# A change to a kernel

A Trainium2 kernel in Tile. Each change is traced through the code before it is run; then its result is given, and at the end why.

## The reference

~~~python
import numpy as np
import jax
import jax.numpy as jnp
def _softmax(x, axis=-1):
    return jax.nn.softmax(x, axis=axis)
def _gelu(x):
    return jax.nn.gelu(x, approximate=True)
def _silu(x):
    return jax.nn.silu(x)
def _sigmoid(x):
    return jax.nn.sigmoid(x)
def _layernorm(x, axis=-1, eps=1e-05):
    m = jnp.mean(x, axis=axis, keepdims=True)
    v = jnp.var(x, axis=axis, keepdims=True)
    return (x - m) / jnp.sqrt(v + eps)
def _scatter_add(tgt, idx, src, axis=0):
    return tgt.at[idx].add(src)
def _segment_sum(src, seg, n):
    return jax.ops.segment_sum(src, seg, n)
kernel_name = 'mk_seq_preln_d1_jaxref_r8_61decb'
def setup_inputs(seed: int=0):
    np.random.seed(seed)
    _w = jnp.asarray
    def _L0_attn_setup():
        import jax, jax.numpy as jnp
        import numpy as np
        import math
        NH, NKV, D = (32, 8, 128)
        def _alibi_slopes(n):
            cp2 = 2 ** math.floor(math.log2(n))
            base = 2.0 ** (-8.0 / cp2)
            slopes = base ** np.arange(1, cp2 + 1, dtype=np.float32)
            if cp2 != n:
                extra_base = 2.0 ** (-4.0 / cp2)
                extra = extra_base ** np.arange(1, 1 + 2 * (n - cp2), 2, dtype=np.float32)
                slopes = np.concatenate([slopes, extra])
            return slopes.astype(np.float32)
        key = jax.random.key(seed)
        k1, k2, k3 = jax.random.split(key, 3)
        B, S, H = (4, 128, 512)
        qkv_out = NH * D + 2 * NKV * D
        return {'hidden_states': jax.random.normal(k1, (B, S, H), jnp.float32) * 0.02, 'w_qkv': jax.random.normal(k2, (H, qkv_out), jnp.float32) * 0.02, 'w_o': jax.random.normal(k3, (NH * D, H), jnp.float32) * 0.02}
    _L0_attn_in = _L0_attn_setup()
    def _L0_ffn_setup():
        import jax, jax.numpy as jnp
        import numpy as np
        IN_F = 512
        OUT_F = 512
        N_CLUSTERS = 64
        THRESHOLD = 0.01
        TEMPERATURE = 0.1
        BATCH, SEQ = (4, 256)
        key = jax.random.key(seed)
        k1, k2, k3, k4, k5 = jax.random.split(key, 5)
        s = 1.0 / np.sqrt(IN_F)
        return {'input': jax.random.normal(k1, (BATCH, SEQ, IN_F), dtype=jnp.float32), 'weight': jax.random.normal(k2, (OUT_F, IN_F), dtype=jnp.float32) * s, 'bias': jax.random.uniform(k3, (OUT_F,), dtype=jnp.float32, minval=-s, maxval=s), 'centroids': jax.random.normal(k4, (N_CLUSTERS, IN_F), dtype=jnp.float32) * s, 'assignments': jax.random.randint(k5, (OUT_F,), 0, N_CLUSTERS, dtype=jnp.int32)}
    _L0_ffn_in = _L0_ffn_setup()
    _d = {'L0_attn_hidden_states': _L0_attn_in['hidden_states'], 'L0_attn_w_qkv': _L0_attn_in['w_qkv'], 'L0_attn_w_o': _L0_attn_in['w_o'], 'L0_ffn_weight': _L0_ffn_in['weight'], 'L0_ffn_bias': _L0_ffn_in['bias'], 'L0_ffn_centroids': _L0_ffn_in['centroids'], 'L0_ffn_assignments': _L0_ffn_in['assignments']}
    _x0 = _d['L0_attn_hidden_states']
    _d['L0_attn_hidden_states'] = jax.random.normal(jax.random.fold_in(jax.random.key(seed), 1), (8, 256, 512), dtype=_x0.dtype)
    del _x0
    return _d
def reference(L0_attn_hidden_states, L0_attn_w_qkv, L0_attn_w_o, L0_ffn_weight, L0_ffn_bias, L0_ffn_centroids, L0_ffn_assignments):
    def _L0_attn_ref(hidden_states, w_qkv, w_o):
        import jax, jax.numpy as jnp
        import numpy as np
        import math
        NH, NKV, D = (32, 8, 128)
        def _alibi_slopes(n):
            cp2 = 2 ** math.floor(math.log2(n))
            base = 2.0 ** (-8.0 / cp2)
            slopes = base ** np.arange(1, cp2 + 1, dtype=np.float32)
            if cp2 != n:
                extra_base = 2.0 ** (-4.0 / cp2)
                extra = extra_base ** np.arange(1, 1 + 2 * (n - cp2), 2, dtype=np.float32)
                slopes = np.concatenate([slopes, extra])
            return slopes.astype(np.float32)
        B, S, H = hidden_states.shape
        G = NH // NKV
        scale = D ** (-0.5)
        qkv = hidden_states @ w_qkv
        q = qkv[..., :NH * D].reshape(B, S, NKV, G, D)
        k = qkv[..., NH * D:NH * D + NKV * D].reshape(B, S, NKV, D)
        v = qkv[..., NH * D + NKV * D:].reshape(B, S, NKV, D)
        scores = jnp.einsum('bqhgd,bkhd->bhgqk', q, k) * scale
        slopes = jnp.asarray(_alibi_slopes(NH)).reshape(NKV, G)
        pos = jnp.arange(S)
        rel = pos[:, None] - pos[None, :]
        sqrt_dist = jnp.sqrt(jnp.maximum(rel, 0).astype(jnp.float32))
        bias = -slopes[:, :, None, None] * sqrt_dist
        bias = jnp.where(rel[None, None] >= 0, bias, -jnp.inf)
        attn = jax.nn.softmax(scores + bias[None], axis=-1)
        out = jnp.einsum('bhgqk,bkhd->bqhgd', attn, v).reshape(B, S, NH * D)
        return out @ w_o
    def _L0_ffn_ref(input, weight, bias, centroids, assignments):
        import jax, jax.numpy as jnp
        import numpy as np
        IN_F = 512
        OUT_F = 512
        N_CLUSTERS = 64
        THRESHOLD = 0.01
        TEMPERATURE = 0.1
        BATCH, SEQ = (4, 256)
        shape = input.shape
        x = input.reshape(-1, shape[-1])
        dots = jax.nn.softmax(x @ centroids.T / TEMPERATURE, axis=-1)
        hits = dots > THRESHOLD
        query_sel = jnp.any(hits, axis=1)
        cluster_sel = jnp.any(hits, axis=0)
        row_sel = cluster_sel[assignments]
        dense = x @ weight.T + bias
        out = jnp.where(query_sel[:, None] & row_sel[None, :], dense, jnp.zeros((), dense.dtype))
        return out.reshape(*shape[:-1], -1)
    x = L0_attn_hidden_states
    x = x + _L0_attn_ref(_layernorm(x, axis=-1), L0_attn_w_qkv, L0_attn_w_o)
    x = x + _L0_ffn_ref(_layernorm(x, axis=-1), L0_ffn_weight, L0_ffn_bias, L0_ffn_centroids, L0_ffn_assignments)
    return x
_drawn_inputs = setup_inputs
def setup_inputs(seed=0):
    import zlib
    import numpy as np
    out = dict(_drawn_inputs(seed))
    spreads = {}
    factors = {'L0_ffn_bias': 3.354}
    for name, (base, spread) in spreads.items():
        noise = np.random.default_rng([zlib.crc32(name.encode()), seed]).standard_normal(out[name].shape)
        drawn = base * np.exp(spread * noise) if base else spread * noise
        out[name] = jnp.asarray(drawn.astype(out[name].dtype))
    for name, factor in factors.items():
        out[name] = (out[name] * factor).astype(out[name].dtype)
    return out
~~~

## The kernel

This version passes the check below. Parts that the changes do not touch are left out, as marked.

~~~python
import math
from contextlib import ExitStack
import numpy as np
import concourse.bass as bass
import concourse.bacc as bacc
import concourse.tile as tile
from concourse import mybir
from concourse.bass import ts
from concourse.bass_utils import run_bass_kernel_spmd
from concourse.masks import make_identity
from concourse._compat import with_exitstack
F32 = mybir.dt.float32
I32 = mybir.dt.int32
AF = mybir.ActivationFunctionType
ALU = mybir.AluOpType
AX = mybir.AxisListType
PSUM = bass.MemoryType.PSUM
B, S, H = 8, 256, 512
NH, NKV, D = 32, 8, 128
G = NH // NKV
NCL = 64
P = 128
NC_H = H // P
PT_TOK = 2 * S
NPAIR = B // 2
TPP = PT_TOK // P
NT = B * S // P
EPS = 1e-5
THRESHOLD = 0.01
TEMPERATURE = 0.1
MASKED = 3.0e38
X2_BUFS = 8
Q = P // 2
DQ = 5 * Q
def alibi_slopes(n):
    base = 2.0 ** (-8.0 / n)
    return [float(s) for s in base ** np.arange(1, n + 1, dtype=np.float32)]
def sqrt_distances():
    r = np.arange(P // 2)
    quarter = lambda *n: np.concatenate([r + i * (P // 2) for i in n])
    def block(k, q):
        k, q = k[:, None], q[None, :]
        return np.where(q >= k, np.sqrt(np.maximum(q - k, 0).astype(np.float32)), np.float32(MASKED))
    own = block(r, r)
    d = np.concatenate([block(quarter(0, 1), quarter(1, 3, 2)), np.concatenate([own, own]),
                        block(quarter(3, 2), quarter(3))], axis=1)
    return np.ascontiguousarray(d.astype(np.float32))
# ... lines 48 to 60 left out
):
    nc = tc.nc
    xf = x.flatten_outer_dims()
    of = out.flatten_outer_dims()
    slopes = alibi_slopes(NH)
    ctx.enter_context(tc.manual_schedule())
    const = ctx.enter_context(tc.tile_pool(name="const", bufs=1))
    wpool = ctx.enter_context(tc.tile_pool(name="w", bufs=1))
    work = ctx.enter_context(tc.tile_pool(name="work", bufs=1))
    small = ctx.enter_context(tc.tile_pool(name="small", bufs=4))
    dram = ctx.enter_context(tc.tile_pool(name="dram", bufs=4, space=bass.MemoryType.DRAM))
    p_acc = ctx.enter_context(tc.tile_pool(name="p_acc", bufs=3, space=PSUM))
    p_long = ctx.enter_context(tc.tile_pool(name="p_long", bufs=1, space=PSUM))
    p_sc = ctx.enter_context(tc.tile_pool(name="p_sc", bufs=2, space=PSUM))
    p_tp = ctx.enter_context(tc.tile_pool(name="p_tp", bufs=1, space=PSUM))
    x2_hbm = [dram.tile([PT_TOK, H], F32, tag=f"x2_hbm{p}", name=f"x2_hbm{p}", bufs=1) for p in range(NPAIR - 2)]
    y_hbm = [dram.tile([PT_TOK, H], F32, tag=f"y_hbm{p}", name=f"y_hbm{p}", bufs=1) for p in range(NPAIR - 2)]
    alibi_hbm = [dram.tile([P, G * DQ], F32, tag=f"al_hbm{kv}", name=f"al_hbm{kv}", bufs=1) for kv in range(NKV)]
    sub = ALU.subtract
    gp, ve = nc.gpsimd.tensor_tensor, nc.vector.tensor_tensor
    def a_side(raw, s1, s2, s4):
        return dict(A11=raw[0], A12=raw[1], A21=raw[2], A22=raw[3], S1=s1, S2=s2, S3=raw[2], S4=s4)
    def b_side(raw, t1, t2, t4):
        return dict(B11=raw[0], B12=raw[1], B21=raw[2], B22=raw[3], T1=t1, T2=t2, T3=raw[1], T4=t4)
    def a_sums(tt, a, which="S1 S2 S3 S4"):
        for s in which.split():
            if callable(a[s]):
                a[s] = a[s]()
            if s == "S1":
                tt(a["S1"], a["A21"], a["A22"], ALU.add)
            elif s == "S2":
                tt(a["S2"], a["S1"], a["A11"], sub)
            elif s == "S3":
                tt(a["S3"], a["A11"], a["A21"], sub)
            else:
                tt(a["S4"], a["A12"], a["S2"], sub)
    def b_sums(tt, b, which="T1 T2 T3 T4"):
        for s in which.split():
            if callable(b[s]):
                b[s] = b[s]()
            if s == "T1":
                tt(b["T1"], b["B12"], b["B11"], sub)
            elif s == "T2":
                tt(b["T2"], b["B22"], b["T1"], sub)
            elif s == "T3":
                tt(b["T3"], b["B22"], b["B12"], sub)
            else:
                tt(b["T4"], b["B21"], b["T2"], sub)
    FACTORS = {1: ("A11", "B11"), 2: ("A12", "B21"), 3: ("S4", "B22"), 4: ("A22", "T4"),
               5: ("S1", "T1"), 6: ("S2", "T2"), 7: ("S3", "T3")}
    def strassen(name, tag, a, b, pairs, c, n):
        ps = {}
        def product(i, bank, first):
            mms = pairs(a[FACTORS[i][0]], b[FACTORS[i][1]])
            for j, (cols, lhsT, rhs) in enumerate(mms):
                nc.tensor.matmul(bank[:, cols], lhsT=lhsT, rhs=rhs, start=first and j == 0,
                                 stop=j == len(mms) - 1, skip_group_check=True)
        def like(bank, x):
            return bank[:, :n] if len(x.shape) == 2 else bank[:, :n].rearrange("p (e t) -> p e t", e=x.shape[1])
        def step(i):
            if i in (1, "5p") or i == 5 and 5 not in ps:
                at = 1 if i == 1 else 5
                pool, t = (p_long, tag) if i == 1 else (p_acc, "acc")
                ps[at] = pool.tile([P, 512], F32, tag=t, name=f"ps_{name}{'ac'[at == 5]}")
# ... lines 125 to 130 left out
            elif i == 2:
                bank = p_acc.tile([P, 512], F32, tag="acc", name=f"ps_{name}b")
# ... lines 133 to 140 left out
    x2 = {}
    def load_x2(t):
        x2[t] = work.tile([P, H], F32, tag="x2", name=f"x2_{t}", bufs=X2_BUFS)
        nc.sync.dma_start(x2[t], xf[ts(t, P), :])
    xn_sb = {}
    wv, wk, wq, wo = {}, {}, {}, {}
    HH = H // 2
    def load_wv(p, half, behind=None):
        w = wpool.tile([P, NC_H, 512], F32, tag="wv", name="wv")
        if behind is not None:
            nc.gpsimd.tensor_copy(w[:, 0, :1], behind[:, 0, :1])
        nc.sync.dma_start(
            w, w_qkv[:, (NH + NKV) * D + half * 512 : (NH + NKV) * D + (half + 1) * 512]
            .rearrange("(c p) n -> p c n", p=P))
        wv[p, half] = [w[:, 2 * k : 2 * k + 2, ts(m, HH)] for m in range(2) for k in range(2)]
    def load_w_ffn():
        w = wpool.tile([P, NC_H, H + NCL], F32, tag="wv", name="w_ffn")
        nc.sync.dma_start(w[:, :, :H], w_ffn_t.rearrange("(c p) n -> p c n", p=P))
        nc.sync.dma_start(w[:, :, H:], centroids_t.rearrange("(c p) n -> p c n", p=P))
        return w
    def load_wk(p, j, between=None):
        w = wpool.tile([P, NC_H, 2 * D], F32, tag="wk", name="wk")
        src = w_qkv[:, (NH + 2 * j) * D : (NH + 2 * j + 2) * D].rearrange("(c p) n -> p c n", p=P)
        if between is None:
            nc.sync.dma_start(w, src)
        else:
            nc.sync.dma_start(w[:, :, :D], src[:, :, :D])
            between()
            nc.sync.dma_start(w[:, :, D:], src[:, :, D:])
        wk[p, j] = [w[:, 2 * k : 2 * k + 2, ts(m, D)] for m in range(2) for k in range(2)]
    def sum_weights(tt, blocks, at, n, which="S1 S2 S3 S4"):
        s = wpool.tile([P, 3, 2, n], F32, tag="e_t", name="e_t")
        blocks[at] = a_side(blocks[at], *(s[:, j] for j in range(3)))
        a_sums(tt, blocks[at], which)
    def load_wq(g):
        kv = g % NKV
        w = wpool.tile([P, NC_H, G * D], F32, tag="wq", name="wq", bufs=2)
        nc.sync.dma_start(
            w, w_qkv[:, kv * G * D : (kv + 1) * G * D].rearrange("(c p) n -> p c n", p=P))
        v = w.rearrange("p (k c) (e m d) -> p k c e m d", k=2, e=2, m=2)
        s = [lambda n=n, b=b: wpool.tile([P, 2, 2, D], F32, tag=f"wq_{n}", name=f"wq_{n}", bufs=b)
             for n, b in (("s1", 2), ("s2", 1), ("s4", 1))]
        wq[g] = a_side([v[:, k, :, :, m, :] for m in range(2) for k in range(2)], *s)
    def load_wo(g):
        kv = g % NKV
        w = wpool.tile([P, 2, 2, 2, HH], F32, tag="wo", name="wo", bufs=2)
        nc.sync.dma_start(
            w.rearrange("p e k n c -> p (e k) (n c)"),
            w_o[kv * G * D : (kv + 1) * G * D, :].rearrange("(h p) n -> p h n", p=P))
        t = [lambda n=n, b=b: wpool.tile([P, 2, HH], F32, tag=f"wo_{n}", name=f"wo_{n}", bufs=b)
             for n, b in (("t1", 2), ("t2", 1), ("t4", 1))]
        wo[g] = b_side([w[:, :, k, n, :] for k in range(2) for n in range(2)], *t)
# ... lines 193 to 195 left out
    eps = const.tile([P, 1], F32, name="eps")
    nc.gpsimd.memset(eps, EPS)
    ones = const.tile([P, P], F32, name="ones")
    nc.gpsimd.memset(ones, 1.0)
    ident = const.tile([P, P], F32, name="ident")
    make_identity(nc, ident)
    dist_sb = const.tile([P, DQ], F32, name="dist_sb")
    nc.gpsimd.dma_start(dist_sb, dist)
    prob_max = const.tile([P, NCL], F32, name="prob_max")
    nc.vector.memset(prob_max, 0.0)
    bias_bc = const.tile([P, H], F32, name="bias_bc")
    def norm_stats(*tiles):
        n = len(tiles)
        mv = small.tile([P, 2, 2], F32, tag="mv", name="mv", bufs=2)[:, :n]
        for j, t in enumerate(tiles):
            stats = small.tile([P, 6], F32, tag="stats", name=f"stats_{t}")
            nc.vector.bn_stats(stats, x2[t])
            nc.vector.bn_aggr(mv[:, j], stats)
        return mv, tiles
    def norm_root(found):
        mv, tiles = found
        rstd = small.tile([P, 2], F32, tag="rstd", name="rstd", bufs=2)[:, : len(tiles)]
        nc.scalar.activation(rstd, mv[:, :, 1], AF.Sqrt, bias=eps)
        return mv, tiles, rstd
    def norm_scale(found):
        mv, tiles, rstd = found
        nc.vector.reciprocal(rstd, rstd)
        shift = small.tile([P, 2], F32, tag="shift", name="shift", bufs=2)[:, : len(tiles)]
        nc.vector.scalar_tensor_tensor(shift, mv[:, :, 0], -1.0, rstd, ALU.mult, ALU.mult)
        return tiles, rstd, shift
    def norm_write(found, tags=("xn", "xn"), by_vector=False):
        tiles, rstd, shift = found
        for j, t in enumerate(tiles):
            xn = xn_sb[t] = work.tile([P, H], F32, tag=tags[j], name=f"xn_{t}", bufs=2)
            if by_vector:
                nc.vector.tensor_scalar(xn, x2[t], rstd[:, j : j + 1], shift[:, j : j + 1], ALU.mult, ALU.add)
                continue
            nc.scalar.activation(xn, x2[t], AF.Identity, bias=shift[:, j : j + 1], scale=rstd[:, j : j + 1])
    def normalise(found, tags=("xn", "xn")):
        norm_write(norm_scale(norm_root(found)), tags)
    def transpose_into(dst, xn, t, tp=None, copy=nc.scalar.copy):
        if tp is None:
            tp = p_tp.tile([P, 512], F32, tag="tp", name=f"tpx_{t}")
        for c in range(NC_H):
            nc.tensor.transpose(tp[:, ts(c, P)], xn[:, ts(c, P)], ident)
        copy(dst, tp.rearrange("p (c q) -> p c q", c=NC_H))
    xT = {}
    xB = {}
    def norm_tile(p, i, **kw):
        if i == 0:
            xT[p] = work.tile([P, NC_H, PT_TOK], F32, tag="xT", name="xT", bufs=2)
        t = p * TPP + i
        transpose_into(xT[p][:, :, ts(i, P)], xn_sb[t], t, **kw)
    def sum_x(p, which):
        if p in xB:
            b_sums(ve, xB[p], which)
            return
        s = work.tile([P, 3, 2, S], F32, tag="xT_t", name="xT_t")
        xB[p] = b_side([xT[p][:, 2 * k : 2 * k + 2, ts(n, S)] for k in range(2) for n in range(2)],
                       *(s[:, j] for j in range(3)))
        b_sums(ve, xB[p], which)
    kT_sb, qT_sb, v_sb = {}, {}, {}
    def project_v(p, half, i):
        if i == 0:
            v_sb[p, half] = work.tile([P, TPP, 512], F32, tag="v", name="v", bufs=2)
        v = v_sb[p, half]
        return strassen("v", "aw", wv[p, half], xB[p],
                        lambda w, x: [(slice(0, HH), x[:, c, ts(i, P)], w[:, c, :]) for c in range(2)],
                        [v[:, n * 2 + i, ts(m, HH)] for m in range(2) for n in range(2)], HH)
    def project_k(p, j):
        kT = kT_sb[p, j] = work.tile([P, 2, PT_TOK], F32, tag="kT", name="kT", bufs=2)
        return strassen("k", "aw", wk[p, j], xB[p],
                        lambda w, x: [(slice(0, S), w[:, c, :], x[:, c, :]) for c in range(2)],
                        [kT[:, m, ts(n, S)] for m in range(2) for n in range(2)], S)
    def project_q(g):
        qT = qT_sb[g] = work.tile([P, G, PT_TOK], F32, tag="qT", name="qT", bufs=2)
        v = qT.rearrange("p (e m) t -> p e m t", m=2)
        return strassen("q", "aq", wq[g], xB[g // NKV],
                        lambda w, x: [(ts(e, S), w[:, c, e, :], x[:, c, :]) for e in range(2) for c in range(2)],
                        [v[:, :, m, ts(n, S)] for m in range(2) for n in range(2)], 512)
    bias_sb = {}
    def alibi_bias(g):
        p, kv = divmod(g, NKV)
        t = bias_sb[g] = work.tile([P, G * DQ], F32, tag="alibi", name="alibi", bufs=2)
# ... lines 280 to 292 left out
    AT_E, AT_D = G * 3 * Q, G * 4 * Q
    J0, JS = AT_D // 32, G * DQ // 32
    QT = Q // 32
    s_sb, inv_sb, bc_sb = {}, {}, {}
    quarters = lambda t0, at, n: slice(t0 + at * Q, t0 + (at + n) * Q)
    def scores(u, i):
        g, bb = divmod(u, 2)
# ... lines 300 to 302 left out
        if i == 0:
            s_sb[u] = work.tile([P, G * DQ], F32, tag="s", name="s", bufs=3)
        s = s_sb[u]
        if i < 2:
            n = 6 * Q
            sc = p_sc.tile([P, 512], F32, tag="sc", name="sc")[:, :n]
            nc.tensor.matmul(sc, lhsT=kT[:, quarters(t0, 0, 2)], rhs=qT[:, 2 * i : 2 * i + 2, quarters(t0, 1, 3)],
                             start=True, stop=True)
            nc.vector.scalar_tensor_tensor(s[:, ts(i, n)], sc, D ** -0.5, bias[:, ts(i, n)], ALU.mult, ALU.add)
        else:
            sc = p_tp.tile([P, 512], F32, tag="tp", name="sc_late")
            for k, (half, key, query) in enumerate(((0, 0, 0), (1, 3, 3), (0, 2, 2), (1, 3, 2))):
                nc.tensor.matmul(sc[ts(half, Q), ts(k // 2, G * Q)], lhsT=kT[:, quarters(t0, key, 1)],
                                 rhs=qT[:, :, quarters(t0, query, 1)], start=k < 2, stop=True, skip_group_check=True)
            nc.vector.scalar_tensor_tensor(s[:, AT_E:], sc, D ** -0.5, bias[:, AT_E:], ALU.mult, ALU.add)
    def over_keys(s, r, which, op):
        a = r[:, which * J0 : which * J0 + JS]
        nc.vector.tensor_reduce(a, s.rearrange("p (j q) -> p j q", q=32), AX.X, op, apply_transpose=True)
        first = a[:, : AT_E // 32].rearrange("p (h j) -> p h j", h=G)
        own = a[:, AT_E // 32 : J0]
        rest = a[:, J0:]
        heads = lambda x: x.rearrange("p (h j) -> p h j", h=G)
        nc.vector.tensor_tensor(first[:, :, QT : 2 * QT], first[:, :, QT : 2 * QT], heads(rest), op)
        nc.vector.tensor_tensor(first[Q:, :, 2 * QT :], first[Q:, :, 2 * QT :], heads(own[Q:]), op)
        nc.vector.memset(own[Q:], -MASKED if op == ALU.max else 0.0)
    def over_quadrants(u, r, has_max, has_sum):
        lo, hi = (0 if has_max else J0), (2 * J0 if has_sum else J0)
        tp = p_tp.tile([P, 512], F32, tag="tp", name="tp_r")
        nc.tensor.transpose(tp[:hi, :P], r[:, :hi], ident)
        row = small.tile([2 * J0, 32], F32, tag="row", name="row", bufs=2)
        for on, a, b, op in ((has_max, 0, J0, ALU.max), (has_sum, J0, 2 * J0, ALU.add)):
            if on:
                nc.vector.tensor_reduce(row[a:b], tp[a:b, :P].rearrange("j (c q) -> j q c", q=32), AX.X, op)
        if has_sum:
            nc.vector.reciprocal(row[J0:], row[J0:])
        hbm = dram.tile([2 * J0, 32], F32, tag="row_hbm", name="row_hbm")
        nc.sync.dma_start(hbm[lo:hi], row[lo:hi])
        flat = lambda x: x.rearrange("j q -> (j q)")
        for on, i in ((has_max, 0), (has_sum, 1)):
            if on:
                if i == 0 or u == 0:
                    bc_sb[u] = work.tile([P, 2, AT_D], F32, tag="bc", name="bc")
                to = bc_sb[min(u, NU - 1)][:, i if u < NU else 0]
                if i == 1:
                    inv_sb[u - 1] = to
                    nc.sync.dma_start(to, flat(hbm[J0:]).partition_broadcast(P))
                else:
                    nc.sync.dma_start(to, flat(hbm[:J0]).partition_broadcast(P))
    def subtract_max(u, i):
        s, mx = s_sb[u], bc_sb[u][:, 0]
        heads = lambda x: x.rearrange("p (h q) -> p h q", h=G)
        mx_of = lambda quarter: heads(mx[:, :AT_E])[:, :, ts((1, 3, 2).index(quarter), Q)]
        if i == 0:
            gp(s[:, :AT_E], s[:, :AT_E], mx[:, :AT_E], sub)
            gp(s[:Q, AT_E:AT_D], s[:Q, AT_E:AT_D], mx[:Q, AT_E:], sub)
        else:
            for at, own, quarter in ((AT_E, slice(Q, P), 2), (AT_D, slice(0, P), 3)):
                x = heads(s[own, at : at + G * Q])
                gp(x, x, mx_of(quarter)[own], sub)
    o_sb = {}
    av_sb = {}
    def attend(u, i):
        g, bb = divmod(u, 2)
        p, kv = divmod(g, NKV)
        v = v_sb[p, kv // 4]
        vc = ts(kv % 4, D)
        i0 = bb * 2
        heads = lambda x: x.rearrange("p (h q) -> p h q", h=G)
        pT, inv = s_sb[u], inv_sb[u]
        first, inv_first = heads(pT[:, :AT_E]), heads(inv[:, :AT_E])
        mm = lambda out, lhsT, rhs, start, stop: nc.tensor.matmul(out, lhsT=lhsT, rhs=rhs, start=start, stop=stop,
                                                                  skip_group_check=True)
        if i == 0:
            a, b = av_sb[u] = [p_acc.tile([P, 512], F32, tag="acc", name="av") for _ in range(2)]
            mm(a[:, : G * Q], v[:Q, i0, vc], pT[:Q, AT_E:AT_D], True, False)
            mm(heads(b)[:, :, Q:], v[Q:, i0 + 1, vc], heads(pT[Q:, AT_E:AT_D]), True, False)
            return
        a, b = av_sb[u]
        if i == 1:
            oT = work.tile([P, 2, 2, 2, P], F32, tag="oT", name="oT")
            o_s = work.tile([P, 3, 2, P], F32, tag="o_s", name="o_s")
# ... lines 384 to 386 left out
        if i == 1:
            mm(heads(b), v[:, i0, vc], first[:, :, Q:], False, False)
            mm(heads(b)[:, :, :Q], v[:, i0 + 1, vc], heads(pT[:, AT_D:]), False, True)
            ve(out[:, :, 1, :], heads(b), inv_first[:, :, Q:], ALU.mult)
            a_sums(gp, o_sb[u][1], "S1")
        else:
            mm(a[:, G * Q :], v[:, i0, vc], first[:, :, :Q], False, True)
            ve(out[:, :, 0, :Q], heads(a[:, : G * Q]), heads(inv[:, AT_E:]), ALU.mult)
            ve(out[:, :, 0, Q:], heads(a[:, G * Q :]), inv_first[:, :, :Q], ALU.mult)
            a_sums(gp, o_sb[u][1], "S2 S3 S4")
    late_adds = []
    def project_out(u):
        direct = u == NU - 1
        g, bb = divmod(u, 2)
        a, b = o_sb[u][1], wo[g]
        t = g // NKV * TPP + bb * 2
        c11, c12, c21, c22 = (x2[t + m][:, ts(n, HH)] for m in range(2) for n in range(2))
        snap = None if direct else work.tile([P, 3, HH], F32, tag="snap", name="snap")
        ps = {}
        def product(i, bank, first):
            x, y = a[FACTORS[i][0]], b[FACTORS[i][1]]
            for e in range(2):
                nc.tensor.matmul(bank[:, :HH], lhsT=x[:, e, :], rhs=y[:, e, :], start=first and e == 0,
                                 stop=e == 1, skip_group_check=True)
        def step(i):
            if i in (1, 6, 7, 4):
                if i == 1:
                    ps[1] = p_long.tile([P, 512], F32, tag="aw", name="ps_oa")
                product(i, ps[1], i == 1)
                if i == 4:
                    nc.vector.tensor_add(c21, c21, ps[1][:, :HH])
                else:
                    j, c = {1: (0, c11), 6: (1, c12), 7: (2, c22)}[i]
                    if direct:
                        nc.vector.tensor_add(c, c, ps[1][:, :HH])
                        return
                    nc.scalar.copy(snap[:, j], ps[1][:, :HH])
                    late_adds.append((c, snap[:, j]))
            elif i == 2:
                bank = p_acc.tile([P, 512], F32, tag="acc", name="ps_ob")
                product(2, bank, True)
                nc.vector.tensor_add(c11, c11, bank[:, :HH])
            else:
                if i == 5:
                    ps[5] = p_acc.tile([P, 512], F32, tag="acc", name="ps_oc")
                product(i, ps[5], i == 5)
                c = c22 if i == 5 else c12
                nc.vector.tensor_add(c, c, ps[5][:, :HH])
        return step
    def flush_adds():
        for c, s in late_adds:
            gp(c, c, s, ALU.add)
        late_adds.clear()
    y_sb, xnT_sb, stores = {}, {}, []
    def ffn_transpose(t, tag="xnT", **kw):
        xnT_sb[t] = work.tile([P, NC_H, P], F32, tag=tag, name=f"xnT_{tag}")
        transpose_into(xnT_sb[t], xn_sb[t], t, **kw)
    ffn_sb = {}
    SPLIT = (1, 2, 3)
    def ffn_product(t, w, at, n, bank, chunks=range(NC_H)):
        for c in chunks:
            nc.tensor.matmul(bank[:, :n], lhsT=xnT_sb[t][:, c, :], rhs=w[:, c, at : at + n],
                             start=c == 0, stop=c == NC_H - 1)
    def ffn_logits_product(t, w_ffn, pool=p_sc, tag="sc"):
        lg = pool.tile([P, 512], F32, tag=tag, name="lg")
        ffn_product(t, w_ffn, H, NCL, lg)
        ffn_sb[t] = lg[:, :NCL]
    def ffn_dense(t, w_ffn, chunks=range(NC_H), pool=p_acc, tag="acc"):
        if 0 in chunks:
            y_sb[t] = [pool.tile([P, 512], F32, tag=tag, name="ps_f")]
        ffn_product(t, w_ffn, 0, H, y_sb[t][0], chunks)
    def ffn_second(t, w_ffn):
        second = p_sc.tile([P, 512], F32, tag="sc", name="ps_lg")
        ffn_product(t, w_ffn, HH, HH + NCL, second)
        ffn_sb[t] = second[:, HH : HH + NCL]
        y_sb[t] = [None, second[:, :HH]]
    def ffn_first(t, w_ffn):
        first = p_acc.tile([P, 512], F32, tag="acc", name="ps_f")
        ffn_product(t, w_ffn, 0, HH, first)
        y_sb[t][0] = first[:, :HH]
    def ffn_max(t):
        lg = ffn_sb[t]
        nmax = small.tile([P, 1], F32, tag="cmax", name="cmax")
        nc.vector.tensor_reduce(nmax, lg, AX.X, ALU.max, negate=True)
        nc.vector.tensor_scalar(nmax, nmax, 1.0 / TEMPERATURE, None, ALU.mult)
        ffn_sb[t] = lg, nmax
    def ffn_exp(t, e=None):
        lg, nmax = ffn_sb[t]
        if e is None:
            e = small.tile([P, NCL], F32, tag="e", name="e", bufs=3)
        esum = small.tile([P, 1], F32, tag="esum", name="esum")
        nc.scalar.activation(e, lg, AF.Exp, bias=nmax, scale=1.0 / TEMPERATURE, accum_out=esum)
        ffn_sb[t] = e, esum
    def ffn_bias_add(t, y=None):
        if y is None:
            y = work.tile([P, H], F32, tag="y", name="y", bufs=2)
        n = H // len(y_sb[t])
        for h, ps in enumerate(y_sb[t]):
            nc.vector.tensor_add(y[:, ts(h, n)], ps, bias_bc[:, ts(h, n)])
        y_sb[t] = y
    def ffn_hits(t):
        e, esum = ffn_sb[t]
        nc.vector.reciprocal(esum, esum)
        nc.vector.scalar_tensor_tensor(prob_max, e, esum, prob_max, ALU.mult, ALU.max)
    def ffn_qsel(t):
        e, rec = ffn_sb[t]
        qsel = small.tile([P, 1], F32, tag="qsel", name="qsel")
        nc.vector.tensor_reduce(qsel, e, AX.X, ALU.max)
        nc.vector.tensor_scalar(qsel, qsel, rec, THRESHOLD, ALU.mult, ALU.is_gt)
        ffn_sb[t] = qsel
    def ffn_end(t):
        p, i = divmod(t, TPP)
        y, qsel = y_sb[t], ffn_sb[t]
        if t in SPLIT:
            nc.vector.tensor_scalar(y, y, qsel, None, ALU.mult)
        else:
            nc.vector.scalar_tensor_tensor(y, y, qsel, x2[t], ALU.mult, ALU.add)
        if p < NPAIR - 2:
            stores.append((y_hbm[p][ts(i, P), :], y))
            stores.append((x2_hbm[p][ts(i, P), :], x2[t]))
    NG = NPAIR * NKV
    NU = 2 * NG
    SPP = 2 * NKV
    onehot = const.tile([NCL, H], F32, name="onehot")
    def load_assignments():
        asg = work.tile([NCL, H], I32, tag="y", name="asg", bufs=2)
        nc.sync.dma_start(asg, assignments.partition_broadcast(NCL))
        return asg
    def onehot_of_columns(asg):
        wrap = work.tile([NCL, H], F32, tag="y", name="wrap", bufs=2)
        nc.vector.tensor_copy(onehot, asg)
        nc.vector.tensor_scalar(wrap, onehot, 0.0, float(NCL), ALU.is_lt, ALU.mult)
        nc.vector.tensor_add(onehot, onehot, wrap)
        nc.vector.tensor_scalar(onehot, onehot, 0.0, float(NCL - 1), ALU.max, ALU.min)
        cid_i = const.tile([NCL, 1], I32, name="cid_i")
        nc.gpsimd.iota(cid_i, pattern=[[0, 1]], base=0, channel_multiplier=1)
        cid = const.tile([NCL, 1], F32, name="cid")
        nc.vector.tensor_copy(cid, cid_i)
        nc.vector.tensor_scalar(onehot, onehot, cid, None, ALU.is_equal)
    warm = small.tile([P, 1], F32, tag="qsel", name="warm")
    nc.scalar.activation(warm, eps, AF.Sqrt)
    tp1 = p_sc.tile([P, 512], F32, tag="sc", name="tpx_1")
    tp2 = p_sc.tile([P, 512], F32, tag="sc", name="tpx_2")
    for i in range(6):
        nc.tensor.matmul(tp1[:, :P], lhsT=ones, rhs=ones, start=True, stop=True)
    for i in range(6):
        h = slice(i % 2 * 64, i % 2 * 64 + 64)
        nc.tensor.matmul((tp1, tp2)[i % 2][:, :P], lhsT=ones[h, :], rhs=ones[h, :], start=True, stop=True)
    for i in range(6):
        h = slice(i % 2 * 64, i % 2 * 64 + 64)
        nc.tensor.matmul(tp1[h, :P], lhsT=ones[:, :64], rhs=ones, start=True, stop=True)
    found0 = norm_root(norm_stats(0))
    found1 = norm_root(norm_stats(1))
    norm_write(norm_scale(found0))
    norm_write(norm_scale(found1), by_vector=True)
    found23 = norm_stats(2, 3)
    norm_tile(0, 0)
    sum_x(0, "")
    norm_tile(0, 1, tp=tp1)
    norm_write(norm_scale(norm_root(found23)), tags=("y", "y"))
    sum_weights(gp, wk, (0, 0), D, "S1")
    load_wv(0, 0, wk[0, 0]["S1"])
    a_sums(gp, wk[0, 0], "S2 S3 S4")
    a_sums(gp, wq[0], "S1 S2")
    load_wq(1)
    load_wo(0)
    nc.sync.dma_start(bias_bc, ffn_bias.partition_broadcast(P))
    k, q = project_k(0, 0), project_q(0)
    k(1), k(2)
    norm_tile(0, 2, tp=tp2, copy=nc.vector.tensor_copy)
    norm_tile(0, 3)
    sum_x(0, "T1 T2")
    a_sums(gp, wq[0], "S3 S4")
    alibi_bias(0)
    q(1), q(2)
    sum_x(0, "T3 T4")
    k("5p"), q(6), k(6), q(7), k(7), k(5), q(4), k(4)
    q_first = q
    a_sums(gp, wq[1], "S1 S2 S3")
    w_ffn = None
    y_late = None
    back = []
    last = NT - TPP
    first_late = last - TPP
    found = None
    for u in range(NU + 2):
# ... lines 573 to 575 left out
        own, old, out_ = u < NU, 0 < u <= NU, u >= 2
        more_q, more_p = own and g + 1 < NG, own and p + 1 < NPAIR
        r = small.tile([P, J0 + JS], F32, tag="r", name="r", bufs=2) if own or old else None
        nothing = lambda i: None
# ... lines 580 to 587 left out
        flush_adds()
        if bb == 0 and g >= 1:
            b_sums(gp, wo[g - 1], "T2 T4")
        if 1 < u < NU:
            subtract_max(u - 1, 0), subtract_max(u - 1, 1)
        e, qq = nothing, nothing
        if own and u > 0 and slot in (0, 1, 8, 9):
            e = project_v(p, slot // 8, bb)
        elif own and slot in (3, 7, 11):
            e = project_k(p, (slot + 1) // 4)
        elif more_p and slot == 15:
            e = project_k(p + 1, 0)
        if more_q:
# ... lines 601 to 604 left out
        def w(*steps):
            for i in steps:
                if out_:
                    if i == 1:
                        ww[0] = project_out(u - 2)
                    ww[0](i)
# ... lines 611 to 640 left out
        def norm(part):
            nonlocal found
            if t_norm is not None:
                found = (lambda _: norm_stats(t_norm, t_norm + 1), norm_root, norm_scale, norm_write)[part](found)
                if part == 3:
                    nc.scalar.activation(small.tile([P, 1], F32, tag="qsel", name="warm"), eps, AF.Exp)
        def max_and_old():
            over_keys(s_sb[u], r, 0, ALU.max)
            if u > 0 and slot in (0, 8):
                a_sums(ve, wv[p, slot // 8], "S3 S4")
        def more_sums():
            if more_p and slot == 14:
                sum_x(p + 1, "T3 T4")
        def exp_old():
            if u > 1:
                first = s_sb[u - 1][:, :AT_E]
                nc.scalar.activation(first, first, AF.Exp)
        def exp_rest():
            if u > 1:
                rest = s_sb[u - 1][:, AT_E:]
                nc.scalar.activation(rest, rest, AF.Exp)
        def sum_old():
            if old:
                over_keys(s_sb[u - 1], r, 1, ALU.add)
        alone = u == 0 or NU - 2 <= u < NU
        def rows_max():
            if alone:
                over_quadrants(u, r, True, False)
        def rows():
            if old:
                over_quadrants(u, r, own and not alone, True)
        def behind_rows():
            f(3)
            norm(2)
            if own and (slot == 7 or slot == 15 and more_p):
                sum_weights(ve, wv, (p, 1) if slot == 7 else (p + 1, 0), HH, "S1 S2")
            if more_p and slot == 13:
                sum_x(p + 1, "T1 T2")
        def av(i):
            if out_:
                attend(u - 2, 1 + i)
        def x(i):
            if more_p and slot in (11, 12):
                norm_tile(p + 1, 2 * (slot - 11) + i, copy=(nc.vector.tensor_copy, nc.scalar.copy)[i])
        if u == 0:
            k(3), max_and_old()
            sum_weights(ve, wv, (0, 0), HH, "")
            e = project_v(0, 0, 0)
            q_first("5p"), e(1), q_first(5), e(2), rows_max(), q_first(3)
            a_sums(ve, wv[0, 0])
            qq(1), qq(2), e(6), e(7), e(5), qq(6), e(4), e(3), qq(7)
        elif u == 1:
            e(1), qq(4), e(2), max_and_old(), sum_old(), e(6), qq(5), e(7), e(5), e(4), e(3), qq(3), rows()
        elif bb == 0 and own:
            qq(1), e(1), max_and_old(), e(2), f(0), av(0), e(6), exp_old(), av(1), exp_rest(), more_sums(), f(1), rows_max(), f(1.5), e(7), qq(2)
            if u == 4:
                onehot_of_columns(asg)
            f(2), norm(0), e(5), e(4), qq(6), e(3), x(0), w(1), x(1), sum_old(), w(2, 5, 6), norm(1)
            if slot == 12 and more_p:
                rows(), qq(7)
            else:
# ... lines 702 to 719 left out
        elif bb == 0:
            sum_old(), av(0), f(0), av(1), f(1), rows()
            ffn_first(t_ffn, w_ffn), w(1, 5)
            ffn_max(t_ffn), ffn_exp(t_ffn)
            f(2), w(6)
            flush_adds()
            ffn_hits(t_old), ffn_qsel(t_old), ffn_end(t_old)
            w(2, 7)
            flush_adds()
# ... lines 729 to 731 left out
        else:
            av(0), f(0), ffn_hits(t_old), ffn_qsel(t_old)
            found = norm_scale(norm_root(found))
            av(1), norm_write(found, tags=("y", "y")), f(1), ffn_end(t_old)
# ... lines 736 to 740 left out
            ffn_transpose(last + 1, "snap", tp=p_long.tile([P, 512], F32, tag="aq", name="tpx_late"))
            norm_write(norm_scale(found))
            ffn_hits(t_ffn), w(4), ffn_qsel(t_ffn)
            normalise(norm_stats(last + 3))
            ffn_first(t_ffn, w_ffn)
        for dst, src in stores:
            nc.sync.dma_start(dst, src)
        stores.clear()
        if bb == 0:
            if own and g + 2 < NG:
                load_wq(g + 2)
            if more_q:
                alibi_bias(g + 1)
                a_sums(gp, wq[g + 1], "S4")
            if slot in (2, 6, 10) and own or more_p and slot == 14:
                sum_weights(gp, wk, (p + (slot == 14), (slot + 2) // 4 % 4), D)
        else:
            if own and g + 2 < NG:
                a_sums(gp, wq[g + 2], "S1 S2 S3")
            if own:
                b_sums(gp, wo[g], "T1 T3")
            if more_q:
                load_wo(g + 1)
        if own and slot in (0, 4, 8):
            load_wk(p, slot // 4 + 1)
        if more_p and slot == 12:
            load_wk(p + 1, 0)
        if own and slot == 1 and 0 < p < NPAIR - 1 or u == NU - 6:
            w_ffn = load_w_ffn()
        if own and slot == (6 if 0 < p < NPAIR - 1 else 4):
            load_wv(p, 1)
        if more_p and slot == 10:
            load_wv(p + 1, 0)
        if more_p and slot == 8:
            for i in range(TPP):
                load_x2((p + 1) * TPP + i)
        if u == 2:
            asg = load_assignments()
        if u == NU - 3:
            y_late = work.tile([P, TPP, H], F32, tag="v", name="y_late", bufs=2)
        if u == NU:
            for i, (tag, pool) in enumerate((("xT", work), ("wq", wpool))):
                both = []
                for hbm in (x2_hbm[i], y_hbm[i]):
                    t = pool.tile([P, TPP, H], F32, tag=tag, name=f"back_{tag}", bufs=2)
                    nc.sync.dma_start(t, hbm.rearrange("(i p) h -> p i h", p=P))
                    both.append(t)
                back.append(both)
            y_last = [work.tile([P, 2, H], F32, tag=tag, name=f"y_{tag}", bufs=2) for tag in ("kT", "alibi")]
    y_of = lambda i: y_last[i // 2][:, i % 2, :]
    copy = nc.vector.tensor_copy
    ffn_logits_product(last, w_ffn)
    ffn_transpose(last + 2, copy=copy)
    ffn_bias_add(last - 1, y_late[:, TPP - 1, :])
    ffn_logits_product(last + 1, w_ffn, p_long, "aq")
    ffn_transpose(last + 3, "o_s", tp=p_acc.tile([P, 512], F32, tag="acc", name="tpx_late"), copy=copy)
    ffn_max(last), ffn_exp(last)
    ffn_max(last + 1), ffn_exp(last + 1)
    ffn_logits_product(last + 2, w_ffn, p_long, "aw"), ffn_logits_product(last + 3, w_ffn)
    ffn_max(last + 2), ffn_exp(last + 2)
    ffn_max(last + 3), ffn_exp(last + 3, work.tile([P, NCL], F32, tag="kT", name="e_last", bufs=2))
    ffn_dense(last, w_ffn, (0, 1, 2))
    for i in range(TPP):
        ffn_hits(last + i)
    hits = work.tile([P, NCL], F32, tag="s", name="hits", bufs=3)
    nc.vector.tensor_scalar(hits, prob_max, THRESHOLD, None, ALU.is_gt)
    cnt = p_tp.tile([P, 512], F32, tag="tp", name="cnt")
    nc.tensor.matmul(cnt[:NCL, :P], lhsT=hits, rhs=ones, start=True, stop=True)
    ffn_qsel(last)
    csel = work.tile([NCL, P], F32, tag="oT", name="csel")
    nc.vector.tensor_scalar(csel, cnt[:NCL, :P], 0.0, None, ALU.is_gt)
    rsel = p_tp.tile([P, 512], F32, tag="tp", name="rsel")
    nc.tensor.matmul(rsel, lhsT=csel, rhs=onehot, start=True, stop=True)
    ffn_end(last - 1)
    for i in (1, 2, 3):
        ffn_qsel(last + i)
    for i in range(TPP):
        nc.vector.scalar_tensor_tensor(y_of(i), bias_bc, ffn_sb[last + i], x2[last + i], ALU.mult, ALU.add)
    ffn_dense(last, w_ffn, (3,)), ffn_dense(last + 1, w_ffn), ffn_dense(last + 2, w_ffn)
    for h, (pool, tag) in enumerate(((p_acc, "acc"), (p_sc, "sc"))):
        half = pool.tile([P, 512], F32, tag=tag, name="ps_f")
        ffn_product(last + 3, w_ffn, h * HH, HH, half)
        y_sb[last + 3] = y_sb.get(last + 3, []) + [half[:, :HH]]
    rsel_sb = work.tile([P, H], F32, tag="s", name="rsel_sb", bufs=3)
    def store(t, xt, queue, cols=slice(0, H)):
        if t % 2:
            for i in range(2):
                queue.dma_start(of[t * P + (1 - i) * Q : t * P + (2 - i) * Q, cols], xt[ts(i, Q), cols])
        else:
            queue.dma_start(of[ts(t, P), cols], xt[:, cols])
    def choose(t, mask, xt, yt, queue, cols=slice(0, H), done=False):
        if t >= last and not done:
            for ps in y_sb[t] if len(y_sb[t]) == 1 else [y_sb[t][cols.start // HH]]:
                nc.vector.scalar_tensor_tensor(yt[:, cols], ps, ffn_sb[t], yt[:, cols], ALU.mult, ALU.add)
        nc.vector.copy_predicated(xt[:, cols], mask[:, cols].bitcast(I32), yt[:, cols])
        store(t, xt, queue, cols)
    def choose_split(t, queue):
        xt, yt = back[0][0][:, t, :], back[0][1][:, t, :]
        gp(yt, yt, rsel_sb, ALU.mult)
        gp(xt, xt, yt, ALU.add)
        store(t, xt, queue)
    sp, act = nc.sync, nc.scalar
    choose(8, rsel, x2[8], y_sb[8], sp)
    nc.scalar.copy(rsel_sb, rsel)
    nc.vector.scalar_tensor_tensor(y_of(0), y_sb[last][0], ffn_sb[last], y_of(0), ALU.mult, ALU.add)
    choose(9, rsel, x2[9], y_sb[9], act)
    choose(10, rsel, x2[10], y_sb[10], sp)
    choose_split(SPLIT[0], act)
    choose(11, rsel, x2[11], y_sb[11], sp)
    choose(last, rsel, x2[last], y_of(0), sp, done=True)
    choose(0, rsel, back[0][0][:, 0, :], back[0][1][:, 0, :], sp)
    choose_split(SPLIT[1], act)
    choose(last + 1, rsel, x2[last + 1], y_of(1), sp)
    xt, yt = back[1]
    nc.vector.copy_predicated(xt, rsel.bitcast(I32).unsqueeze(1).to_broadcast([P, TPP, H]), yt)
    to = of[PT_TOK : 2 * PT_TOK, :].rearrange("(b m n p) h -> p b m n h", b=2, m=2, n=2)
    xt = xt.rearrange("p (b m) h -> p b m h", m=2)
    for i in range(2):
        for m in range(2):
            (sp, act)[i].dma_start(to[:, :, m, 1 - i if m else i], xt[ts(i, Q), :, m])
    choose_split(SPLIT[2], act)
    choose(last + 2, rsel, x2[last + 2], y_of(2), sp)
    choose(last + 3, rsel, x2[last + 3], y_of(3), act, slice(0, HH))
    choose(last + 3, rsel, x2[last + 3], y_of(3), sp, slice(HH, H))
def kernel(**inputs):
    arrays = {
        "x": np.ascontiguousarray(
            inputs["L0_attn_hidden_states"].reshape(B, 4, Q, H)[:, [0, 1, 3, 2]].reshape(B, S, H)),
        "w_qkv": np.ascontiguousarray(inputs["L0_attn_w_qkv"]),
        "w_o": np.ascontiguousarray(inputs["L0_attn_w_o"]),
        "w_ffn_t": np.ascontiguousarray(np.asarray(inputs["L0_ffn_weight"]).T),
        "ffn_bias": np.ascontiguousarray(inputs["L0_ffn_bias"]),
        "centroids_t": np.ascontiguousarray(np.asarray(inputs["L0_ffn_centroids"]).T),
        "assignments": np.ascontiguousarray(inputs["L0_ffn_assignments"]),
        "dist": sqrt_distances(),
    }
    nc = bacc.Bacc("TRN2", target_bir_lowering=False, num_devices=1)
    args = [
        nc.dram_tensor(f"in_{name}", a.shape, mybir.dt.from_np(a.dtype), kind="ExternalInput").ap()
        for name, a in arrays.items()
    ]
    args.append(nc.dram_tensor("out_0", (B, S, H), F32, kind="ExternalOutput").ap())
    with tile.TileContext(nc) as tc:
        block_kernel(tc, *args)
    r = run_bass_kernel_spmd(nc, [{f"in_{name}": a for name, a in arrays.items()}], core_ids=[0])
    return r.results[0]["out_0"]
~~~

## The check

Each version is built for the chip and then run in the instruction-level simulator with its race detector on. The run must end, and the outputs must be finite and agree with the reference within bounds. A version can fail by a data race, a semaphore race, a deadlock, NaN or inf, wrong values, a read of memory that it has not written, or a refusal by the build. The simulator fills memory that was never written with NaN and refuses most reads of bytes that still belong to an earlier tile. Tile gives a tile its slot at its first write; tiles of one tag take their slots in the order in which the code first writes them, while other ready work may be reordered; a deadlock over slots is found when the kernel is built.

## Change 1, to the kernel above

~~~diff
--- before.py
+++ after.py
@@ -442,7 +442,7 @@
         xnT_sb[t] = work.tile([P, NC_H, P], F32, tag=tag, name=f"xnT_{tag}")
         transpose_into(xnT_sb[t], xn_sb[t], t, **kw)
     ffn_sb = {}
-    SPLIT = (1, 2, 3)
+    SPLIT = (0, 1, 2, 3)
     def ffn_product(t, w, at, n, bank, chunks=range(NC_H)):
         for c in chunks:
             nc.tensor.matmul(bank[:, :n], lhsT=xnT_sb[t][:, c, :], rhs=w[:, c, at : at + n],
@@ -807,61 +807,64 @@
     cnt = p_tp.tile([P, 512], F32, tag="tp", name="cnt")
     nc.tensor.matmul(cnt[:NCL, :P], lhsT=hits, rhs=ones, start=True, stop=True)
     ffn_qsel(last)
+    nc.scalar.activation(y_of(0), bias_bc, AF.Identity, scale=ffn_sb[last])
+    gp(y_of(0), y_of(0), x2[last], ALU.add)
     csel = work.tile([NCL, P], F32, tag="oT", name="csel")
     nc.vector.tensor_scalar(csel, cnt[:NCL, :P], 0.0, None, ALU.is_gt)
     rsel = p_tp.tile([P, 512], F32, tag="tp", name="rsel")
     nc.tensor.matmul(rsel, lhsT=csel, rhs=onehot, start=True, stop=True)
     ffn_end(last - 1)
-    for i in (1, 2, 3):
-        ffn_qsel(last + i)
-    for i in range(TPP):
-        nc.vector.scalar_tensor_tensor(y_of(i), bias_bc, ffn_sb[last + i], x2[last + i], ALU.mult, ALU.add)
+    ffn_qsel(last + 1), ffn_qsel(last + 2)
+    rsel_sb = work.tile([P, H], F32, tag="s", name="rsel_sb", bufs=3)
+    nc.scalar.copy(rsel_sb, rsel)
     ffn_dense(last, w_ffn, (3,)), ffn_dense(last + 1, w_ffn), ffn_dense(last + 2, w_ffn)
-    for h, (pool, tag) in enumerate(((p_acc, "acc"), (p_sc, "sc"))):
-        half = pool.tile([P, 512], F32, tag=tag, name="ps_f")
+    for h in range(2):
+        half = p_sc.tile([P, 512], F32, tag="sc", name="ps_f")
         ffn_product(last + 3, w_ffn, h * HH, HH, half)
         y_sb[last + 3] = y_sb.get(last + 3, []) + [half[:, :HH]]
-    rsel_sb = work.tile([P, H], F32, tag="s", name="rsel_sb", bufs=3)
-    def store(t, xt, queue, cols=slice(0, H)):
+    sp, act = nc.sync, nc.scalar
+    def store(t, xt, queues, cols=slice(0, H)):
         if t % 2:
             for i in range(2):
-                queue.dma_start(of[t * P + (1 - i) * Q : t * P + (2 - i) * Q, cols], xt[ts(i, Q), cols])
+                queues[i].dma_start(of[t * P + (1 - i) * Q : t * P + (2 - i) * Q, cols], xt[ts(i, Q), cols])
         else:
-            queue.dma_start(of[ts(t, P), cols], xt[:, cols])
-    def choose(t, mask, xt, yt, queue, cols=slice(0, H), done=False):
-        if t >= last and not done:
-            for ps in y_sb[t] if len(y_sb[t]) == 1 else [y_sb[t][cols.start // HH]]:
-                nc.vector.scalar_tensor_tensor(yt[:, cols], ps, ffn_sb[t], yt[:, cols], ALU.mult, ALU.add)
-        nc.vector.copy_predicated(xt[:, cols], mask[:, cols].bitcast(I32), yt[:, cols])
-        store(t, xt, queue, cols)
+            queues[0].dma_start(of[ts(t, P), cols], xt[:, cols])
+    def choose(t, yt, queues, h=0):
+        cols = slice(0, H)
+        if t >= last:
+            ps = y_sb[t][h]
+            cols = ts(h, H // len(y_sb[t]))
+            if h == 0 and t > last:
+                nc.vector.scalar_tensor_tensor(yt, bias_bc, ffn_sb[t], x2[t], ALU.mult, ALU.add)
+            nc.vector.scalar_tensor_tensor(yt[:, cols], ps, ffn_sb[t], yt[:, cols], ALU.mult, ALU.add)
+        nc.vector.copy_predicated(x2[t][:, cols], rsel[:, cols].bitcast(I32), yt[:, cols])
+        store(t, x2[t], queues, cols)
     def choose_split(t, queue):
         xt, yt = back[0][0][:, t, :], back[0][1][:, t, :]
         gp(yt, yt, rsel_sb, ALU.mult)
         gp(xt, xt, yt, ALU.add)
-        store(t, xt, queue)
-    sp, act = nc.sync, nc.scalar
-    choose(8, rsel, x2[8], y_sb[8], sp)
-    nc.scalar.copy(rsel_sb, rsel)
-    nc.vector.scalar_tensor_tensor(y_of(0), y_sb[last][0], ffn_sb[last], y_of(0), ALU.mult, ALU.add)
-    choose(9, rsel, x2[9], y_sb[9], act)
-    choose(10, rsel, x2[10], y_sb[10], sp)
+        store(t, xt, (queue, queue))
+    def choose_back(b):
+        xt, yt = (x[:, 2 * b : 2 * b + 2, :] for x in back[1])
+        nc.vector.copy_predicated(xt, rsel.bitcast(I32).unsqueeze(1).to_broadcast([P, 2, H]), yt)
+        for m in range(2):
+            store(TPP + 2 * b + m, xt[:, m, :], ((sp, sp), (act, act))[m])
+    choose(8, y_sb[8], (sp, sp))
+    choose(9, y_sb[9], (act, act))
+    choose(10, y_sb[10], (sp, sp))
+    choose_back(0)
     choose_split(SPLIT[0], act)
-    choose(11, rsel, x2[11], y_sb[11], sp)
-    choose(last, rsel, x2[last], y_of(0), sp, done=True)
-    choose(0, rsel, back[0][0][:, 0, :], back[0][1][:, 0, :], sp)
-    choose_split(SPLIT[1], act)
-    choose(last + 1, rsel, x2[last + 1], y_of(1), sp)
-    xt, yt = back[1]
-    nc.vector.copy_predicated(xt, rsel.bitcast(I32).unsqueeze(1).to_broadcast([P, TPP, H]), yt)
-    to = of[PT_TOK : 2 * PT_TOK, :].rearrange("(b m n p) h -> p b m n h", b=2, m=2, n=2)
-    xt = xt.rearrange("p (b m) h -> p b m h", m=2)
-    for i in range(2):
-        for m in range(2):
-            (sp, act)[i].dma_start(to[:, :, m, 1 - i if m else i], xt[ts(i, Q), :, m])
-    choose_split(SPLIT[2], act)
-    choose(last + 2, rsel, x2[last + 2], y_of(2), sp)
-    choose(last + 3, rsel, x2[last + 3], y_of(3), act, slice(0, HH))
-    choose(last + 3, rsel, x2[last + 3], y_of(3), sp, slice(HH, H))
+    choose(11, y_sb[11], (sp, act))
+    choose(last, y_of(0), (sp, sp))
+    choose_back(1)
+    choose_split(SPLIT[1], sp)
+    ffn_qsel(last + 3)
+    choose(last + 1, y_of(1), (sp, act))
+    choose_split(SPLIT[2], sp)
+    choose(last + 2, y_of(2), (act, act))
+    choose(last + 3, y_of(3), (sp, sp), 0)
+    choose_split(SPLIT[3], act)
+    choose(last + 3, y_of(3), (sp, act), 1)
 def kernel(**inputs):
     arrays = {
         "x": np.ascontiguousarray(
~~~

### Trace

1. Hunks in order.
- Hunk 1: `SPLIT` gains tile 0; this alters `ffn_end` for t = 0 and the contents of `y_hbm[0]`.
- Hunk 2a: `y_of(0)` (tile `y_last[0]`, tag `kT`) is built by a ScalarE activation and a GpSimd add, before `csel`.
- Hunk 2b: `ffn_qsel(last + 3)` moves late (tag `qsel`, pool `small`, 4 slots); `rsel_sb` (tag `s`) and its copy out of `rsel` (tag `tp`) move earlier.
- Hunk 2c: both halves of tile 15 take tag `sc` (2 banks); half 0 took `acc` (3 banks) before.
- Hunk 2d: `store` takes two queues; `choose` seeds `yt`; `choose_back` replaces the wide predicated copy and four DMAs; the tail is reordered.

2. Constants: NT = 16, TPP = 4, last = 12, HH = 256, Q = 64.

3. `SPLIT`. Does tile 0 end with x + rsel·qsel·y? `ffn_end(0)` now runs `tensor_scalar(y, y, qsel, None, ALU.mult)` and stores y to `y_hbm[0]` rows 0..127. `choose_split(SPLIT[0], act)` reads `back[0][1][:, 0, :]`, multiplies by `rsel_sb`, adds to `xt`. `rsel` is `csel.T @ onehot`, one unit row per column, so 0 or 1. All four tiles 0..3 go through `choose_split`, and none through `choose`. The sum is right.

4. `y_of(0)`. `ffn_qsel(last)` leaves `ffn_sb[12]` as a [128,1] fp32 SBUF tile. The activation writes all of `y_last[0][:, 0, :]` as qsel·bias; the Trainium skill, "ScalarE: Activation LUTs", states that scale may be a per-partition pointer operand, and `norm_write` gives it one. `gp(y_of(0), y_of(0), x2[last], ALU.add)` has SBUF operands only. In `choose(last, ...)`, `t > last` is false, so the seed is kept and ps·qsel is added: x + qsel·(bias + dense).

5. Slot of `y_last[0]`: tag `kT`, 2 slots. `e_last` is written first (in `ffn_exp(last + 3, ...)`), `y_last[0]` second, as before. The two hold both slots, and `e_last` now lives until the late `ffn_qsel(last + 3)`. No third `kT` tile is written afterwards, so nothing waits on it. `y_last[1]` (tag `alibi`) is first written in `choose(14, ...)` by `scalar_tensor_tensor(yt, bias_bc, ...)`, before the accumulate reads it.

6. Tag `qsel`, 4 slots. First-write order now: qsel11 (the loop's final `ffn_qsel(t_ffn)`; the lines that set `t_ffn` are left out), qsel12, qsel13, qsel14, qsel15. qsel11 is last read in `ffn_end(last - 1)`. qsel12 is last read in `choose(last, ...)`, which precedes `ffn_qsel(last + 3)` on VectorE. At that point qsel13 and qsel14 are live, so qsel15 finds a slot. It is written before `choose(last + 3, y_of(3), (sp, sp), 0)`; between, `ffn_sb[15]` is read only by `ffn_qsel`, as the pair `e, rec`. `rec` is the `esum` of tile 15, whose tag gets no later tile.

7. Tag `sc`, 2 banks. Tail order: lg12, lg15, half 0, half 1. lg12 is last read by `ffn_exp(last)`, lg15 by `ffn_exp(last + 3, ...)`; both precede the half products in the code and depend on nothing later. An earlier `ps_lg` from `ffn_second` is read by `ffn_bias_add(last - 1, ...)` at the latest, also earlier. Half 0 and half 1 take the two banks and no further `sc` tile follows. Each group opens with `start=c == 0` in its own bank. Tag `acc` holds dense 12, 13, 14: three tiles for three banks, where the old code needed a fourth.

8. `rsel_sb`, tag `s`, 3 slots: `hits` then `rsel_sb`, the same order; the score tiles were last read in `attend`. Can `nc.scalar.copy(rsel_sb, rsel)` collide with VectorE's `copy_predicated` reads of the same bank? The Trainium skill, "PSUM — Partial Sum Buffer", warns that two engines reading one bank and quadrant at once raise a collision. Both reads address the one pool tile `rsel`, and Tile puts waits between two engines' accesses to one bank of a tile. The copy stands before `choose(8, ...)` in the code, so VectorE waits on ScalarE. The copy waits only on the `rsel` matmul, which waits on `csel`; no cycle forms. ScalarE's neighbour before it, the `y_of(0)` activation, waits on qsel12 and a free `kT` slot, both earlier.

9. `choose` by hand.
- t = 8..11: `cols` = 0:512, predicated copy of `y_sb[t]` into `x2[t]`, as before. `ffn_end(last - 1)` still precedes `choose(11, ...)`.
- t = 13, 14: `len(y_sb[t])` = 1, `ts(0, 512)`; seed qsel·bias + x2[t], add ps·qsel, select.
- t = 15, h = 0: seed over all 512 columns from the untouched `x2[15]`; `ts(0, 256)`; columns 0:256 finish and store.
- t = 15, h = 1: no reseed; `y_sb[15][1]` into columns 256:512.
`y_sb.get(15, [])` is empty at h = 0 as in the old loop, so the list has two entries. Each instruction has at most one PSUM tensor input (`ps` or the mask).

10. `choose_back`. b = 0 slices tiles 0:2 of `back[1]`, stored as t = 4, 5; b = 1 slices 2:4, stored as t = 6, 7. Mask, `xt` and `yt` are all [128,2,512]. Does `store` reproduce the old addressing? Old: partitions `ts(i, Q)` went to rows 512 + 256b + 128m + 64n, with n = i for m = 0 and 1 − i for m = 1. New, t = 4 + 2b + m, base 128t = 512 + 256b + 128m. For t = 5: partitions 0:64 go to rows 704:768, partitions 64:128 to 640:704. For t = 6: rows 768:896 in order. These match, and undo the quarter order [0, 1, 3, 2]. Tiles 4..7 are outside `SPLIT`, so their y already includes x2, which the predicated copy needs.

11. Coverage and ordering. Tiles stored: 8, 9, 10, 4, 5, 0, 11, 12, 6, 7, 1, 13, 2, 14, 15 (left), 3, 15 (right): all sixteen, on disjoint ranges of `of`. No explicit wait is removed; the kernel has none. Each store reads a pool tile after its writer, so Tile orders it by semaphore whichever queue issues it. GpSimd's read of `x2[12]` precedes the predicated write in `choose(last, ...)`, which also depends on that add through `y_of(0)`. GpSimd's consecutive adds and multiplies are elementwise on the same partitions. No tile grows, and `s` and `sc` keep their sizes.

12. Left out: parts of alibi_bias, attend, scores, step, strassen and the loop body; the verdict rests on the printed lines.

13. Forecast. No step reached a fault. The riskiest new accesses are the late `qsel` tile and half 0 in `sc`. The first is closed by `ffn_end(last - 1)` freeing qsel11 ahead of `ffn_qsel(last + 3)`, the second by `ffn_exp(last)` and `ffn_exp(last + 3, ...)` releasing both banks earlier. The version is expected to pass.

Verdict before the run: it passes the check (chance of passing: 88 in 100).

### Result

The version passed the check. It also gave the right result on a Trainium2 chip.

## Why change 1 passed

A near version gave wrong values:

~~~text
output 0 (8, 256, 512): relative error 2.311e-02 (under 2e-2 is asked for); farthest at (6, 199, 466): 2.497584819793701 for 2.645737409591675
~~~

From that version to this one:

~~~diff
--- before.py
+++ after.py
@@ -444,23 +444,16 @@
     ffn_sb = {}
     SPLIT = (0, 1, 2, 3)
-    def ffn_product(t, w, at, n, bank, chunks=range(NC_H), onto=False):
+    def ffn_product(t, w, at, n, bank, chunks=range(NC_H)):
         for c in chunks:
             nc.tensor.matmul(bank[:, :n], lhsT=xnT_sb[t][:, c, :], rhs=w[:, c, at : at + n],
-                             start=c == 0 and not onto, stop=c == NC_H - 1, skip_group_check=onto)
-    def bank_of_bias(t, pool=p_acc, tag="acc", parts=1):
-        n = H // parts
-        y_sb[t] = []
-        for i in range(parts):
-            bank = pool.tile([P, 512], F32, tag=tag, name="ps_f")
-            nc.scalar.copy(bank[:, :n], bias_bc[:, ts(i, n)])
-            y_sb[t].append(bank[:, :n])
+                             start=c == 0, stop=c == NC_H - 1)
     def ffn_logits_product(t, w_ffn, pool=p_sc, tag="sc"):
         lg = pool.tile([P, 512], F32, tag=tag, name="lg")
         ffn_product(t, w_ffn, H, NCL, lg)
         ffn_sb[t] = lg[:, :NCL]
-    def ffn_dense(t, w_ffn, chunks=range(NC_H)):
-        n = H // len(y_sb[t])
-        for i, bank in enumerate(y_sb[t]):
-            ffn_product(t, w_ffn, i * n, n, bank, chunks, onto=True)
+    def ffn_dense(t, w_ffn, chunks=range(NC_H), pool=p_acc, tag="acc"):
+        if 0 in chunks:
+            y_sb[t] = [pool.tile([P, 512], F32, tag=tag, name="ps_f")]
+        ffn_product(t, w_ffn, 0, H, y_sb[t][0], chunks)
     def ffn_second(t, w_ffn):
         second = p_sc.tile([P, 512], F32, tag="sc", name="ps_lg")
@@ -802,5 +795,4 @@
     ffn_logits_product(last + 1, w_ffn, p_long, "aq")
     ffn_transpose(last + 3, "o_s", tp=p_acc.tile([P, 512], F32, tag="acc", name="tpx_late"), copy=copy)
-    bank_of_bias(last)
     ffn_max(last), ffn_exp(last)
     ffn_max(last + 1), ffn_exp(last + 1)
@@ -813,8 +805,9 @@
     hits = work.tile([P, NCL], F32, tag="s", name="hits", bufs=3)
     nc.vector.tensor_scalar(hits, prob_max, THRESHOLD, None, ALU.is_gt)
-    bank_of_bias(last + 1), bank_of_bias(last + 2), bank_of_bias(last + 3, p_sc, "sc", parts=2)
     cnt = p_tp.tile([P, 512], F32, tag="tp", name="cnt")
     nc.tensor.matmul(cnt[:NCL, :P], lhsT=hits, rhs=ones, start=True, stop=True)
     ffn_qsel(last)
+    nc.scalar.activation(y_of(0), bias_bc, AF.Identity, scale=ffn_sb[last])
+    gp(y_of(0), y_of(0), x2[last], ALU.add)
     csel = work.tile([NCL, P], F32, tag="oT", name="csel")
     nc.vector.tensor_scalar(csel, cnt[:NCL, :P], 0.0, None, ALU.is_gt)
@@ -825,7 +818,9 @@
     rsel_sb = work.tile([P, H], F32, tag="s", name="rsel_sb", bufs=3)
     nc.scalar.copy(rsel_sb, rsel)
-    ffn_dense(last, w_ffn, (3,))
-    for i in range(1, TPP):
-        ffn_dense(last + i, w_ffn)
+    ffn_dense(last, w_ffn, (3,)), ffn_dense(last + 1, w_ffn), ffn_dense(last + 2, w_ffn)
+    for h in range(2):
+        half = p_sc.tile([P, 512], F32, tag="sc", name="ps_f")
+        ffn_product(last + 3, w_ffn, h * HH, HH, half)
+        y_sb[last + 3] = y_sb.get(last + 3, []) + [half[:, :HH]]
     sp, act = nc.sync, nc.scalar
     def store(t, xt, queues, cols=slice(0, H)):
@@ -840,5 +835,7 @@
             ps = y_sb[t][h]
             cols = ts(h, H // len(y_sb[t]))
-            nc.vector.scalar_tensor_tensor(yt[:, cols], ps, ffn_sb[t], x2[t][:, cols], ALU.mult, ALU.add)
+            if h == 0 and t > last:
+                nc.vector.scalar_tensor_tensor(yt, bias_bc, ffn_sb[t], x2[t], ALU.mult, ALU.add)
+            nc.vector.scalar_tensor_tensor(yt[:, cols], ps, ffn_sb[t], yt[:, cols], ALU.mult, ALU.add)
         nc.vector.copy_predicated(x2[t][:, cols], rsel[:, cols].bitcast(I32), yt[:, cols])
         store(t, x2[t], queues, cols)
~~~

The exposed place is how the bias joins the dense product of tiles 12 to 15. The passing version keeps it out of PSUM. Each group opens with `start=c == 0`. The bias enters in SBUF, through the `y_of(0)` activation for tile 12 and through `scalar_tensor_tensor(yt, bias_bc, ffn_sb[t], x2[t], ...)` for tiles 13 to 15. `ps` is added afterwards.

The near version seeded the banks with `nc.scalar.copy(bank[:, :n], bias_bc[:, ts(i, n)])` and ran every matmul of `ffn_dense` without a start (`start=c == 0 and not onto`). The deciding rule is in the Trainium skill, "PSUM — Partial Sum Buffer". ScalarE writes leave the written-bits alone, and a matmul without the first flag overwrites wherever the bit is clear, so only a zero seed is safe.

The message fits this. Index (6, 199) is row 1735, in tile 13, whose bank has tag `acc`. The gap is 0.14815, and the bias bound is 3.354/√512 = 0.14823, so the gap is within what one lost bias term can make. Column 466 lies above `HH`. An earlier user such as `ffn_first` or `ps_oc` starts a bank but writes only `[:, :HH]`, which leaves columns 256:512 clear. Such a user is the likely source of the clear bits; the message does not name it. The near version on a chip: not run.

The trace in hindsight. Steps 4, 7 and 9 decided it: the bias is built in SBUF, and "Each group opens with `start=c == 0`". Step 13 ranked slot reuse as the top risk and did not name the PSUM seed.

Step 8 is false in "The copy waits only on the `rsel` matmul". The copy is the first write of `rsel_sb`, so it also needs one of the 3 `s` slots.

Three claims rested on left-out lines: qsel11 in step 6, the last read of `ps_lg` in step 7, and "the kernel has none" in step 11. Step 12 is therefore false in "the verdict rests on the printed lines", and its list of left-out parts omits lines 48 to 60 and 193 to 195.

The build settles the `qsel`, `sc`, `kT` and `s` slot doubts. The chip run confirms the values and the store addressing.

To carry over. When a change moves a bias or other addend around a matmul group, check that the group's first matmul has not lost its start flag and that the addend is added after the group or put through the PE. A nonzero seed written by ScalarE or VectorE is lost wherever an earlier start left the written-bits clear.
